# A change to a kernel

A Trainium2 kernel in raw Bass. Each change is traced through the code before it is run; then its result is given, and at the end why.

## The inputs

From the reference program:

~~~python
kernel_name = 'mk_gnn_ffn_d1_gnn_r8_28f693'
~~~

The reference program's inputs, by name, type and shape:

~~~text
x: float32 [6250, 256]
src: int32 [100000]
dst: int32 [100000]
edge_type_500: int32 [100000]
L0_gnn_relation_emb: float32 [500, 256]
L0_gnn_msg_w: float32 [4, 64, 64]
L0_gnn_msg_b: float32 [4, 64]
L0_gnn_upd_w: float32 [4, 64, 64]
L0_gnn_upd_b: float32 [4, 64]
L0_gnn_gate_w: float32 [1, 256]
L0_gnn_gate_b: float32 [1]
L0_ffn_Wr: float32 [256, 8]
L0_ffn_br: float32 [8]
L0_ffn_W1: float32 [8, 256, 256]
L0_ffn_b1: float32 [8, 256]
L0_ffn_g1: float32 [8, 256]
L0_ffn_be1: float32 [8, 256]
L0_ffn_m1: float32 [8, 256]
L0_ffn_v1: float32 [8, 256]
L0_ffn_W2: float32 [8, 256, 256]
L0_ffn_b2: float32 [8, 256]
L0_ffn_g2: float32 [8, 256]
L0_ffn_be2: float32 [8, 256]
L0_ffn_m2: float32 [8, 256]
L0_ffn_v2: float32 [8, 256]
L0_ffn_Wo: float32 [8, 256, 256]
L0_ffn_bo: float32 [8, 256]
~~~

## The kernel

This version passes the check below. Parts that the changes do not touch are left out, as marked.

~~~python
from contextlib import ExitStack
from math import ceil, sqrt
import numpy as np
import concourse.bass as bass
from concourse import mybir
P = 128
D = 256
DX = 260
NE = 8
W = 64
SB = 4
SE = SB * P
# ... lines 13 to 23 left out
    nt = -(-n // P)
# ... lines 25 to 47 left out
def build(nc, a, out, n, e, nrel):
    fp32, f32r, i32, bf16 = mybir.dt.float32, mybir.dt.float32r, mybir.dt.int32, mybir.dt.bfloat16
    ALU, ACT, AX = mybir.AluOpType, mybir.ActivationFunctionType, mybir.AxisListType
    NT, NSB, GROUPS, END, STEP, LOOP = sizes(n, e)
    NG = len(GROUPS)
# ... lines 53 to 56 left out
    T = 2 * P
# ... lines 58 to 61 left out
    origin = [t0 * P for t0, w in GROUPS]
    wide = [w * P for t0, w in GROUPS]
# ... lines 64 to 71 left out
    with ctx:
        def sb(name, shape, dt=fp32):
            return ctx.enter_context(nc.sbuf_tensor(name, shape, dt))
        def sem(name):
            return ctx.enter_context(nc.semaphore(name))
        WX = 3 * NE * 2 * D
        big = sb("big", [P, max(WX, NT * DX)])
        wts = big[:, 0:WX].rearrange("p (e j k d) -> p e j k d", j=3, e=NE, k=2)
# ... lines 80 to 85 left out
        tb = sb("tb", [RT, 3, TC * P], i32)
        OH = sb("OH", [RT, 2, 4, P], f32r)
        iota_t = sb("iota_t", [RT, 4])
        src = sb("src", [P, NB], i32)
        typ = sb("typ", [P, NB], i32)
        dloc = sb("dloc", [P, NB])
        base_i = sb("base_i", [1, NSB], i32)
        S = sb("S", [P, 2, SB, W])
        carry = sb("carry", [M3, 2, 3, T])
        aT = sb("aT", [M3, 3, T])
        acc = sb("acc", [P, 3, 2, D])
        hgA = sb("hgA", [P, 2, D])
        hgB = sb("hgB", [P, 2, D])
        hxT = sb("hxT", [P, 2, T])
        hT = sb("hT", [P, 2, T])
        h1 = sb("h1", [P, 2, 2, T])
# ... lines 102 to 112 stand in the diff
        zb = sb("zb", [P, 512], bf16)
        eps = sb("eps", [P, 1])
        mean = sb("mean", [P, NT])
        rstd = sb("rstd", [P, NT])
        nmr = sb("nmr", [P, NT])
        ssum, ssq, dsr, hsc, hbi = (hgB[:, 1, i * NT:(i + 1) * NT] for i in range(5))
        small = sb("small", [P, 16])
        flag = sb("flag", [P, 4])
        flag_i = sb("flag_i", [1, 1], i32)
        dd = sb("dd", [P, 2])
        st = sb("st", [P, 2, 6])
        mv = sb("mv", [P, 2, 2])
        rs = sb("rs", [P, 2])
# ... lines 126 to 133 stand in the diff
        g_R, g_dsti, g_ix, g_dwin, g_S = (Rflat[:, lo:hi] for lo, hi in zip([0] + cut[:-1], cut))
        g_dsti = g_dsti.bitcast(i32)
        g_ix = [g_ix[:, s * SB:(s + 1) * SB].bitcast(i32) for s in range(2)]
        g_S = g_S.rearrange("p (b w) -> p b w", b=SB)
        hflat = H[:, :, :].rearrange("p a b -> p (a b)")
        at = [0]
        def part(words):
            at[0] += words
            assert at[0] <= NH * SB * DX
            return hflat[:, at[0] - words:at[0]]
        oh_lo = [part(HB * LO // 2).bitcast(bf16).rearrange("p (c b) -> p c b", b=HB) for i in range(2)]
        oh_hi = [part(HB * HI // 2).bitcast(bf16).rearrange("p (c b) -> p c b", b=HB) for i in range(2)]
        oh_at = at[0] - HB * HI
        iota_cb = part(HB * IC // 2).bitcast(bf16).rearrange("p (c b) -> p c b", b=HB)
        dst_i = part(NB).bitcast(i32)
        lo_b = S[:, :, :, :].rearrange("p a b c -> p (a b c)")[:, 0:NB // 2].bitcast(bf16)
        hi_b = hT[:, :, :].rearrange("p a b -> p (a b)")[:, 0:NB // 2].bitcast(bf16)
        lo_i = hflat[:, 0:NB].bitcast(i32)
        hi_i = hflat[:, NB:2 * NB].bitcast(i32)
        assert 2 * NB <= oh_at + HB * HI // 2
        rext = part(4 * DX).rearrange("p (k c) -> p k c", k=4)
        rel = h1[:, :, :, :].rearrange("p a b c -> p (a b c)").rearrange("p (k c) -> p k c", k=4)
        h2flat = h2[:, :, :, :].rearrange("p a b c -> p (a b c)")
        gwb = h2flat[:, 0:D + 1]
        rprod = Rflat[:, 0:4 * D].rearrange("p (k c) -> p k c", k=4)
        bn = h2flat[:, 2 * D:2 * D + 20 * NE].rearrange("p (l q c) -> p l q c", l=2, q=5)
        ones0 = h2flat[0:1, 3 * D:3 * D + P]
        half = hgB[0:LO, 0, 0:P]
# ... lines 162 to 167 stand in the diff
        lrow = aT[0:1, :, :].rearrange("p a b -> p (a b)")[:, NSB:2 * NSB]
        brow = aT[0:1, :, :].rearrange("p a b -> p (a b)")[:, 2 * NSB:3 * NSB]
        sq = hgA[:, 0, :]
        gbc = gwb[:, D:D + 1]
        gate = small[:, 4:8]
        egate = small[:, 8:12]
        mb = small[:, 12:14]
        AGG = ctx.enter_context(nc.psum_tensor("agg", [P, 3, 512], fp32))
        Zp = ctx.enter_context(nc.psum_tensor("z", [P, ZS, 512], fp32))
        PR = ctx.enter_context(nc.psum_tensor("pr", [P, 512], fp32))
        Yp = ctx.enter_context(nc.psum_tensor("y", [P, 2, 512], fp32))
        ps_bins = Yp[0:LO, 0, 0:HI]
        ps_deg = Yp[:, 0, 256:256 + NT]
        ps_base = Yp[:, 1, 0:NSB]
        ps_flag = Yp[0:1, 1, 256:256 + P]
        XC = 7 if NT % 7 == 0 else 1
        XN = NT // XC
        XD = (4 * XN + 6) // 7
        HIT = NB // (2 * HB)
        ld_src, ld_dst, ld_rel, ld_typ, ld_bn, ld_cl, ld_rt = (sem(x) for x in
            ("ld_src", "ld_dst", "ld_relations", "ld_typ", "ld_bn", "ld_clifford", "ld_router"))
        ld_x = [sem(f"ld_xall{c}") for c in range(XC)]
        ld_w = [sem(f"ld_expert{i}") for i in range(NE)]
        x_ld = [sem(f"x_loaded{i}") for i in range(3)]
        gh = [sem(f"h_gathered{i}") for i in range(NH)]
# ... lines 193 to 199 stand in the diff
        oh_t, rel_full, rh_done, rl_done = (sem(x) for x in ("type_onehots", "relations_read", "r_high", "r_low"))
        iotas, consts, pool_own, dloc_done, z_row = (sem(x) for x in
            ("iotas", "consts", "startup_pool", "dloc_done", "zero_row"))
        gsum, gexp, gated, r_ready = (sem(x) for x in ("gate_sum", "gate_exp", "gated", "r_ready"))
        stats, ln_sd, ds_in, ds_sd, hsc_ready, hs_dve, hs_act = (sem(x) for x in
            ("stats", "ln_sd", "ds_in", "ds_sd", "h_scales", "h_scaled_dve", "h_scaled_act"))
        bn_in, bn_sd, bn_done, cl_ready, w2_mm, w2_out = (sem(x) for x in
            ("bn_in", "bn_sd", "bn_done", "clifford_ready", "w2_mm", "w2_copied"))
        bins, oh_done, oh_used, base_mm, flag_in, flag_t, flag_done = (sem(x) for x in
            ("bins", "onehots_done", "onehots_used", "base_mm", "flag_in", "flag_turned", "flag_done"))
        tab_r, tab_h = sem("r_table_stored"), sem("h_table_stored")
        z_dve, z_act = sem("startup_dve"), sem("startup_act")
        z_full, z_free, y_full, y_free = (sem(x) for x in ("z_full", "z_free", "y_full", "y_free"))
        hx_ready, h_ready, at_ready, carried = (sem(x) for x in ("hx_ready", "h_ready", "sums_ready", "carried"))
        dd_sd, var_in, var_sd, sm_in, sm_exp, wg_ready = (sem(x) for x in
            ("dd_sd", "var_in", "var_sd", "sm_in", "sm_exp", "wg_ready"))
        out_ready, out_st, own = sem("out_ready"), sem("out_stored"), sem("vector_own")
        g_idx, g_prod, g_mm, g_dst, issued = (sem(x) for x in
            ("g_idx", "g_products", "g_summed", "g_dst", "superblocks_issued"))
        g_gath = [sem(f"g_gathered{g}") for g in range(NG)]
# ... lines 220 to 225 left out
        Z_GROUP, Y_GROUP = 2 * NE + 2, NE + 6
# ... lines 227 to 233 left out
        EARLY = ("s0", "s1", "s2", "s3")
# ... lines 235 to 240 left out
                general()
            with eng.Else():
                fast()
        with nc.Block() as block:
            @block.sync
            def _(sp):
                sp.dma_start(src[:, :], a["src"]).then_inc(ld_src, 16)
                sp.dma_start(dst_i, a["dst"]).then_inc(ld_dst, 16)
                sp.dma_start(typ[:, :], a["typ"]).then_inc(ld_typ, 16)
                for c in range(XC):
                    sp.dma_start(xall[:, c * XN:(c + 1) * XN, 0:D], a["x"][:, c * XN:(c + 1) * XN, :]).then_inc(ld_x[c], 16)
                    if c == 0:
# ... lines 253 to 259 stand in the diff
                sp.dma_start(bo4, a["bo"]).then_inc(ld_rt, 16)
                def load_x(g):
                    t0, w = GROUPS[g]
                    sp.dma_start(acc[:, g % 3, 0:w, :], a["x"][:, t0:t0 + w, :]).then_inc(x_ld[g % 3], 16)
                def load_types(c):
                    for lo, hi in RT_PARTS:
                        sp.dma_start(tb[lo:hi, c % 3, :], a["typ_row"][c, :].partition_broadcast(hi - lo)).then_inc(tb_ld[c % 3], 16)
                for c in range(min(3, NTC)):
                    load_types(c)
                for g in range(min(3, NG)):
                    load_x(g)
                hv = htab.rearrange("(t p) c -> p t c", p=P)
                for c in range(XC):
                    sp.wait_ge(hs_dve, c + 1)
                    sp.wait_ge(hs_act, c + 1)
                    sp.dma_start(hv[:, c * XN:(c + 1) * XN, :], xall[:, c * XN:(c + 1) * XN, :]).then_inc(tab_h, 16)
                sp.wait_ge(tab_h, 16 * XC)
                for i in range(NE):
                    if i:
                        sp.wait_ge(gh[min(i, early_h) - 1], 64)
                    sp.dma_start(wts[:, i, :, :, :].rearrange("p j k d -> p (j k d)"), a["w"][i, :, :]).then_inc(ld_w[i], 16)
                stored = 0
                for g, (t0, w) in enumerate(GROUPS):
                    sp.wait_ge(out_ready, g + 1)
                    rows = min(n, (t0 + w) * P) - t0 * P
                    full = rows // P
                    if full:
                        sp.dma_start(out[t0 * P:(t0 + full) * P, :].rearrange("(t p) d -> p t d", p=P),
                                     acc[:, g % 3, 0:full, :]).then_inc(out_st, 16)
                        stored += 16
                    if rows > full * P:
                        sp.dma_start(out[(t0 + full) * P:t0 * P + rows, :], acc[0:rows - full * P, g % 3, full, :]).then_inc(out_st, 16)
                        stored += 16
                    if g + 3 < NTC:
                        sp.wait_ge(oh_t, TC * (g + 1))
                        load_types(g + 3)
                    if g + 3 < NG:
                        sp.wait_ge(out_st, stored)
                        load_x(g + 3)
                sp.wait_ge(out_st, stored)
                for i in range(3):
                    sp.wait_ge(tb_ld[i], 32 * len(range(i, NTC, 3)))
                assert NG + 3 >= NTC
            @block.gpsimd
            def _(pool):
                pool.iota(iota_w[:, :], pattern=[[1, T]], base=0, channel_multiplier=0,
                          allow_small_or_imprecise_dtypes=True).then_inc(iotas, 1)
                pool.memset(rext[0:RT, :, D:DX], 0.0).then_inc(pool_own, 1)
                pool.wait_ge(pool_own, 1)
                pool.memset(rext[0:RT, :, D + 1:D + 2], 1.0)
                pool.memset(zrow, 0.0).then_inc(z_row, 1)
                pool.memset(xall[:, :, D:DX], 0.0).then_inc(pool_own, 1)
                pool.wait_ge(pool_own, 2)
                pool.memset(xall[:, :, D + 1:D + 2], 1.0).then_inc(consts, 1)
                pool.memset(eps[:, :], LN_EPS)
                pool.memset(km[:, :, D + 1:D + 2], 0.0)
                pool.memset(W2T[:, :, D:D + 1], 0.0).then_inc(w2_zero, 1)
                pool.memset(zb[:, :], 0.0)
                pool.memset(ones0, 1.0)
                pool.memset(half, 0.0)
# ... lines 320 to 325 stand in the diff
                pool.affine_select(out=half, in_=half, compare_op=ALU.not_equal, fill=1.0,
                                   base=LO, pattern=[[-1, P]], channel_multiplier=1)
                pool.affine_select(out=ident[:, :], in_=ident[:, :], compare_op=ALU.not_equal, fill=1.0,
                                   base=0, pattern=[[-1, P]], channel_multiplier=1).then_inc(consts, 1)
                pool.wait_ge(ld_dst, 16)
                pool.tensor_copy(dloc[:, :], dst_i).then_inc(dloc_done, 1)
                pool.wait_ge(ld_cl, 48)
                pool.tensor_copy(km[:, :, D:D + 1].rearrange("p k o -> p (k o)"), mb).then_inc(cl_ready, 1)
                turned_signs = 1
                for b, q in NEG:
                    kb = km[(b % 2) * 64:(b % 2) * 64 + 64, b // 2, q * 64:q * 64 + 64]
                    us = UT[(q % 2) * 64:(q % 2) * 64 + 64, q // 2, b:D:4]
                    for w_ in (kb, us):
                        pool.wait_ge(cl_ready, turned_signs)
                        pool.tensor_scalar(w_, w_, -1.0, None, ALU.mult).then_inc(cl_ready, 1)
# ... lines 341 to 385 left out
            def _(act):
                s_ = nc.scalar
                count = [0]
                def link(ins):
                    count[0] += 1
                    ins.then_inc(z_act, 1)
                    act.wait_ge(z_act, count[0])
                for lo, hi in RT_PARTS:
                    act.dma_start(rel[lo:hi, :, :], a["rel"][lo:hi, :, :]).then_inc(ld_rel, 16)
                act.dma_start(gwb[0:RT, :], a["gw"].partition_broadcast(RT)).then_inc(ld_rel, 16)
                def sums_of(c):
                    act.wait_ge(ld_x[c], 16)
                    for t in range(c * XN, (c + 1) * XN):
                        link(s_.activation(sq, xall[:, t, 0:D], ACT.Copy, accum_out=ssum[:, t:t + 1]))
# ... lines 400 to 416 left out
                for t in range(NT):
                    link(s_.activation(sq, xall[:, t, 0:D], ACT.Square, bias=mean[:, t:t + 1],
# ... lines 419 to 438 left out
                def zero():
                    s_.activation(AGG[0:M3, :, :], zb[0:M3, :].unsqueeze(1).to_broadcast([M3, 3, 512]), ACT.Copy).then_inc(zeroed, 1)
# ... lines 441 to 444 left out
                def carry_act(g):
# ... lines 446 to 449 left out
                    copy(carry[:, (g + 1) % 2, :, 0:wide[g + 1]], AGG[0:M3, :, w_:w_ + wide[g + 1]]).then_inc(carried, 1)
                    act.wait_ge(carried, g + 1)
                    zero()
                def program(z):
# ... lines 454 to 457 left out
                    def norm_act(g):
                        t0, nt = GROUPS[g]
                        act.wait_ge(x_ld[g % 3], 16 * (g // 3 + 1))
                        for t in range(nt):
                            last = s_.activation(hgA[:, t, :], acc[:, g % 3, t, :], ACT.Identity,
                                                 bias=nmr[:, t0 + t:t0 + t + 1], scale=rstd[:, t0 + t:t0 + t + 1])
                        last.then_inc(hx_ready, 1)
                    def hx_act(g):
                        z_ = full()
                        copy(hxT[:, :, 0:wide[g]], z_[:, :, 0:wide[g]]).then_inc(z_free, 1)
                    def x2_act(g):
                        t0, nt = GROUPS[g]
# ... lines 470 to 476 left out
                    def soft_act(g):
                        t0, nt = GROUPS[g]
# ... lines 479 to 487 left out
                    def ffn(g, hook):
                        for s in range(NE + 2):
                            if s < NE:
                                layer(0, s, h1[:, s % 2, :, :], wide[g])
                            if 0 < s <= NE:
# ... lines 493 to 495 left out
                def fast():
# ... lines 497 to 503 left out
                    for g in range(NG):
                        def hook(p):
                            if g + 1 == NG:
                                return
                            if p == "s0":
# ... lines 509 to 535 left out
            def _(pe):
                pe.wait_ge(cl_ready, 1 + 2 * len(NEG))
                for m in range(3):
                    for k in range(2):
                        last = pe.matmul(AGG[0:M3, m, 0:D], km[:, k, m * M3:(m + 1) * M3], UT[:, k, :],
# ... lines 541 to 558 left out
                def program(z, y):
# ... lines 560 to 567 left out
                    def turn(h, nt):
                        o, no = z_slot()
                        for k in range(2):
                            for t in range(nt):
                                last = pe.transpose(o[:, k, t * P:(t + 1) * P], h[:, t, k * P:(k + 1) * P], ident[:, :])
                        last.then_inc(z_full, 1)
                        return no
                    turned, normed = [0], [0]
                    def hx_pe(g, nt):
                        pe.wait_ge(hx_ready, g + 1)
                        turned[0] = turn(hgA, nt)
                    def ux_pe(g, nt):
                        pe.wait_ge(z_free, turned[0] + ZS)
# ... lines 581 to 587 stand in the diff
                        for t in range(nt):
                            o, no = y_slot()
                            for m in range(3):
                                last = pe.matmul(o[:, 0:D + 1], aT[:, m, t * P:(t + 1) * P], W2T[:, m, :], start=m == 0, stop=m == 2)
                            last.then_inc(y_full, 1)
                    def ht_pe(g, nt):
                        pe.wait_ge(h_ready, g + 1)
                        normed[0] = turn(hgB, nt)
                    def router_pe(g, nt):
                        pe.wait_ge(z_free, normed[0] + ZS)
                        o, no = y_slot()
                        for t in range(nt):
                            for k in range(2):
                                last = pe.matmul(o[:, t * NE:(t + 1) * NE], hT[:, k, t * P:(t + 1) * P], wr[:, k, :],
                                                 start=k == 0, stop=k == 1)
                        last.then_inc(y_full, 1)
                    def ffn(g, nt, hook, fresh=False):
# ... lines 605 to 613 left out
                        for s in range(NE + 2):
                            if s < NE:
                                if fresh:
                                    pe.wait_ge(ld_w[s], 16)
                                layer(w1, hT, s, done1)
                            if 0 < s <= NE:
                                pe.wait_ge(z_free, done1[s - 1] + ZS)
                                layer(w2, h1[:, (s - 1) % 2, :, :], s - 1, done2)
                            if s == 1:
                                pe.wait_ge(wg_ready, g + 1)
                                o, no_w = y_slot()
                                for t in range(nt):
                                    last = pe.transpose(o[0:4 * NE, t * P:(t + 1) * P], wg4[:, t, :, :].bitcast(fp32).rearrange("p q e -> p (q e)"), ident[:, :])
                                last.then_inc(y_full, 1)
                            if s == 3:
# ... lines 629 to 635 stand in the diff
                                pe.wait_ge(z_free, done2[e_] + ZS)
                                o, no = y_slot()
                                for t in range(nt):
                                    for k in range(2):
                                        last = pe.matmul(o[:, t * D:(t + 1) * D], h2[:, e_ % 2, k, t * P:(t + 1) * P],
                                                         wo[:, e_, k, :], start=k == 0, stop=k == 1)
                                last.then_inc(y_full, 1)
                            hook(f"s{s}")
                    return hx_pe, ux_pe, x2_pe, ht_pe, router_pe, ffn
                def sb_pe(J, j):
                    col = pe.value_load(base_i[0:1, ds(J, 1)], min_val=0, max_val=512 - W)
                    pe.wait_ge(prod, J + 1)
                    if not isinstance(J, int) or J + 1 < NSB:
# ... lines 649 to 661 left out
                def ready(pe):
                    pe.wait_ge(w2_out, 1)
                    pe.wait_ge(ld_rt, 64)
                    pe.wait_ge(zeroed, 1)
                def group(steps, g, nt, nxt, last_nxt, early, late, g0):
                    hx_pe, ux_pe, x2_pe, ht_pe, router_pe, ffn = steps
                    def hook(p):
                        if p == "s1" and nxt:
                            hx_pe(g + 1, nxt)
                        if p == "s2" and nxt:
                            ux_pe(g + 1, nxt)
# ... lines 673 to 675 left out
                        if p == "s4" and nxt:
                            x2_pe(g + 1, nxt)
                        if p == "s5" and nxt and not last_nxt:
                            pe.wait_ge(zeroed, g + 3)
                        if p == "s7" and nxt:
                            ht_pe(g + 1, nxt)
                        if p == "s8" and nxt:
                            router_pe(g + 1, nxt)
# ... lines 684 to 687 left out
                def fast():
# ... lines 689 to 692 left out
                    tiles = [w for t0, w in GROUPS] + [0, 0]
# ... lines 694 to 722 left out
                def general():
# ... lines 724 to 726 left out
                    for g in range(NG):
                        pe.wait_ge(zeroed, g + 1)
                        with pe.Fori(0, NSB) as J:
                            pe.wait_ge(g_prod, J + (g * NSB + 1))
                            for b in range(SB):
                                for m in range(3):
                                    last = pe.matmul(AGG[0:M3, m, 0:T], H[:, 0, b * DX + m * M3:b * DX + (m + 1) * M3],
                                                     g_S[:, b, :], start=False, stop=True, skip_group_check=True)
                            last.then_inc(g_mm, 1)
                        nt = GROUPS[g][1]
# ... lines 737 to 744 left out
            def _(dve):
                v = nc.vector
                count = [0]
                def link(ins):
                    count[0] += 1
                    ins.then_inc(z_dve, 1)
                    dve.wait_ge(z_dve, count[0])
                v.memset(ps_bins, 0.0).then_inc(oh_done, 1)
                dve.wait_ge(iotas, 1)
                v.tensor_copy(iota_cb, iota_w[:, 0:IC].unsqueeze(2).to_broadcast([P, IC, HB]))
                dve.wait_ge(ld_src, 16)
                v.tensor_scalar(lo_i, src[:, :], LO - 1, None, ALU.bitwise_and)
                link(v.tensor_scalar(hi_i, src[:, :], 6, None, ALU.logical_shift_right))
# ... lines 758 to 760 left out
                link(v.tensor_tensor(rprod[0:RT, :, :], rel[0:RT, :, :], gwb[0:RT, 0:D].unsqueeze(1).to_broadcast([RT, 4, D]), ALU.mult))
                link(v.reduce_sum(gate[0:RT, :], rprod[0:RT, :, :], AX.X))
                v.tensor_scalar(gate[0:RT, :], gate[0:RT, :], gbc[0:RT, :], None, ALU.add).then_inc(gsum, 1)
                dve.wait_ge(bins, 1)
                dve.sem_inc(oh_used, 2)
                def onehots(lo, hi):
                    if lo == hi:
                        return
                    with dve.Fori(lo, hi) as i:
                        for h in range(2):
                            dve.wait_ge(oh_used, i * 2 + h + 1)
                            for oh, part_, m in ((oh_hi[h], hi_b, HI), (oh_lo[h], lo_b, LO)):
                                last = v.tensor_tensor(oh, iota_cb[:, 0:m, :],
                                                       part_[:, ds(i * (2 * HB) + h * HB, HB)].unsqueeze(1).to_broadcast([P, m, HB]),
                                                       ALU.is_equal)
# ... lines 776 to 779 left out
                link(v.tensor_scalar(egate[0:RT, :], egate[0:RT, :], 1.0, None, ALU.add))
# ... lines 781 to 789 left out
                v.tensor_tensor(nmr[:, :], mean[:, :], rstd[:, :], ALU.mult).then_inc(nm_ready, 1)
                dve.wait_ge(ds_sd, 1)
                link(v.reciprocal(dsr, dsr))
                link(v.tensor_tensor(hsc, rstd[:, :], dsr, ALU.mult))
                v.tensor_tensor(hbi, mean[:, :], hsc, ALU.mult).then_inc(hsc_ready, 1)
# ... lines 795 to 797 left out
                for t in range(NT):
                    if t % XN < XD:
                        last = v.tensor_scalar(xall[:, t, 0:D], xall[:, t, 0:D], hsc[:, t:t + 1], hbi[:, t:t + 1],
                                               ALU.mult, ALU.add)
# ... lines 802 to 804 left out
                v.tensor_tensor(RL[:, :, :], rext[0:RT, :, :], RH[:, :, :].bitcast(fp32), ALU.subtract).then_inc(rl_done, 1)
                dve.wait_ge(ld_bn, 16)
                v.tensor_scalar(bns[:, :, 0, :], bn[:, :, 4, :], BN_EPS, None, ALU.add).then_inc(bn_in, 1)
# ... lines 808 to 812 left out
                link(v.memset(flag[:, :], 0.0))
                link(v.tensor_tensor(brow, dloc[0:1, 0:NB:SB], orow, ALU.subtract))
                v.tensor_scalar(base_i[:, :], brow, 0.0, float(512 - W), ALU.max, ALU.min)
                link(v.tensor_tensor(lrow, brow, lrow, ALU.subtract))
# ... lines 817 to 820 left out
                link(v.tensor_tensor(d4, d4, ps_base.unsqueeze(2).to_broadcast([P, NSB, SB]), ALU.subtract))
                v.reduce_max(flag[:, 0:1], dloc[:, :], AX.X)
                link(v.tensor_reduce(flag[:, 1:2], dloc[:, :], AX.X, ALU.min))
                link(v.tensor_scalar(flag[:, 0:1], flag[:, 0:1], float(1 - W), None, ALU.add))
                link(v.scalar_tensor_tensor(out=flag[:, 0:1], in0=flag[:, 1:2], scalar=-1.0, in1=flag[:, 0:1],
                                            op0=ALU.mult, op1=ALU.max))
                link(v.tensor_tensor(flag[0:1, 0:1], flag[0:1, 0:1], flag[0:1, 2:3], ALU.max))
                v.scalar_tensor_tensor(out=flag[0:1, 0:1], in0=flag[0:1, 3:4], scalar=-1.0, in1=flag[0:1, 0:1],
                                       op0=ALU.mult, op1=ALU.max).then_inc(flag_in, 1)
                dve.wait_ge(flag_t, 1)
                link(v.reduce_max(flag[0:1, 2:3], ps_flag, AX.X))
                v.tensor_copy(flag_i[:, :], flag[0:1, 2:3]).then_inc(flag_done, 1)
                dve.wait_ge(bn_sd, 1)
                link(v.reciprocal(bns[:, :, 0, :], bns[:, :, 0, :]))
                link(v.tensor_tensor(bns[:, :, 0, :], bns[:, :, 0, :], bn[:, :, 1, :], ALU.mult))
                link(v.tensor_tensor(bns[:, :, 1, :], bn[:, :, 0, :], bn[:, :, 3, :], ALU.subtract))
                link(v.tensor_tensor(bns[:, :, 1, :], bns[:, :, 1, :], bns[:, :, 0, :], ALU.mult))
                v.tensor_tensor(bns[:, :, 1, :], bns[:, :, 1, :], bn[:, :, 2, :], ALU.add).then_inc(bn_done, 1)
                dve.wait_ge(w2_mm, 1)
                dve.wait_ge(w2_zero, 1)
                v.tensor_copy(W2T[:, 2, D:D + 1], ident[0:M3, M3 - 1:M3])
                v.tensor_copy(W2T[:, :, 0:D], AGG[0:M3, :, 0:D]).then_inc(w2_out, 1)
# ... lines 843 to 863 stand in the diff
                        dve.wait_ge(carried, g)
                    v.tensor_tensor(aT[:, :, 0:wide[g]], AGG[0:M3, :, 0:wide[g]], carry[:, g % 2, :, 0:wide[g]], ALU.add).then_inc(at_ready, 1)
                def program(y):
                    marks = [0]
                    def link(ins):
                        marks[0] += 1
                        ins.then_inc(own, 1)
                        dve.wait_ge(own, marks[0])
                    def full():
                        i, no = y.next()
                        dve.wait_ge(y_full, no)
                        return Yp[:, i, :], no
                    def ux_dve(g):
# ... lines 877 to 883 stand in the diff
                        nt = GROUPS[g][1]
                        held = []
                        for t in range(nt):
                            held.append(full())
                            last = v.tensor_scalar(dd[:, t:t + 1], held[t][0][:, D:D + 1], 1.0, None, ALU.max)
                        last.then_inc(dd_in, 1)
                        dve.wait_ge(dd_sd, g + 1)
                        link(v.reciprocal(dd[:, 0:nt], dd[:, 0:nt]))
                        for t, (b, no) in enumerate(held):
                            x_ = acc[:, g % 3, t, :]
                            v.scalar_tensor_tensor(out=x_, in0=b[:, 0:D], scalar=dd[:, t:t + 1], in1=x_,
                                                   op0=ALU.mult, op1=ALU.add).then_inc(y_free, 1)
                        dve.wait_ge(y_free, no + YS)
                        for t in range(nt):
                            last = v.bn_stats(st[:, t, :], acc[:, g % 3, t, :])
                        link(last)
                        for t in range(nt):
                            last = v.bn_aggr(mv[:, t, :], st[:, t, :])
                        link(last)
                        v.tensor_scalar(rs[:, 0:nt], mv[:, 0:nt, 1:2].rearrange("p t o -> p (t o)"), LN_EPS, None, ALU.add).then_inc(var_in, 1)
                        dve.wait_ge(var_sd, g + 1)
                        link(v.reciprocal(rs[:, 0:nt], rs[:, 0:nt]))
                        for t in range(nt):
                            last = v.tensor_scalar(hgB[:, t, :], acc[:, g % 3, t, :], mv[:, t, 0:1], rs[:, t:t + 1], ALU.subtract, ALU.mult)
                        last.then_inc(h_ready, 1)
                    def soft_dve(g):
                        nt = GROUPS[g][1]
                        l_ = lg[:, 0:nt, :]
                        b, no = full()
                        v.tensor_tensor(l_, b[:, 0:nt * NE].rearrange("p (t e) -> p t e", e=NE),
                                        br_all[:, :].unsqueeze(1).to_broadcast([P, nt, NE]), ALU.add).then_inc(y_free, 1)
                        dve.wait_ge(y_free, no + YS)
                        link(v.reduce_max(mx[:, 0:nt], l_, AX.X))
                        v.tensor_tensor(l_, l_, mx[:, 0:nt].unsqueeze(2).to_broadcast([P, nt, NE]), ALU.subtract).then_inc(sm_in, 1)
                    def weights_dve(g):
                        nt = GROUPS[g][1]
                        l_ = lg[:, 0:nt, :]
                        dve.wait_ge(sm_exp, g + 1)
                        link(v.reduce_sum(mx[:, 0:nt], l_, AX.X))
                        link(v.reciprocal(mx[:, 0:nt], mx[:, 0:nt]))
                        link(v.tensor_tensor(wg[:, 0:nt, :], l_, mx[:, 0:nt].unsqueeze(2).to_broadcast([P, nt, NE]), ALU.mult))
                        twice = wg[:, 0:nt, :].unsqueeze(2).to_broadcast([P, nt, 2, NE])
                        link(v.tensor_copy(wg4[:, 0:nt, 0:2, :], twice))
                        v.tensor_tensor(wg4[:, 0:nt, 2:4, :], twice, wg4[:, 0:nt, 0:2, :].bitcast(fp32), ALU.subtract).then_inc(wg_ready, 1)
                    def ffn(g, hook):
                        nt = GROUPS[g][1]
                        last_acc = None
                        for s in range(NE + 2):
                            if s == 1:
                                b, no = full()
                                v.tensor_copy(wT[:, 0:nt * P], b[0:4 * NE, 0:nt * P]).then_inc(y_free, 1)
                            if s == 3:
                                b, no = full()
                                x_ = acc[:, g % 3, 0:nt, :].rearrange("p t d -> p (t d)")
                                dve.wait_ge(y_free, last_acc + YS)
                                v.tensor_tensor(x_, x_, b[:, 0:nt * D], ALU.add).then_inc(y_free, 1)
                                last_acc = no
                            if s > 1:
# ... lines 942 to 946 left out
                                for t in range(nt):
                                    last = v.scalar_tensor_tensor(out=acc[:, g % 3, t, :], in0=b[:, t * D:(t + 1) * D],
                                                                  scalar=wg[:, t, e_:e_ + 1], in1=acc[:, g % 3, t, :],
                                                                  op0=ALU.mult, op1=ALU.add)
                                last.then_inc(y_free, 1)
                                last_acc = no
                            if s == NE + 1:
# ... lines 954 to 957 left out
                def types_dve(J):
# ... lines 959 to 965 left out
                    v.tensor_tensor(OH[:, J % 2, :, :], tb[:, c % 3, at_:at_ + P].unsqueeze(1).to_broadcast([RT, 4, P]),
                                    iota_t[:, :].unsqueeze(2).to_broadcast([RT, 4, P]), ALU.is_equal).then_inc(oh_t, 1)
                def sb_dve(J):
                    if J >= NSB:
                        return
                    if J > 1:
                        dve.wait_ge(mm, J - 1)
                    v.tensor_tensor(S[:, J % 2, :, :], dloc[:, J * SB:(J + 1) * SB].unsqueeze(2).to_broadcast([P, SB, W]),
                                    iota_w[:, 0:W].unsqueeze(1).to_broadcast([P, SB, W]), ALU.is_equal)
                    types_dve(J + 1)
                    dve.wait_ge(gr[J % NR], 16 * GB * (J // NR + 1))
                    dve.wait_ge(gh[J % NH], 64 * (J // NH + 1))
                    cut = GB * DX
                    v.tensor_tensor(H[:, J % NH, 0:cut], H[:, J % NH, 0:cut], R[:, J % NR, :], ALU.mult)
                    dve.wait_ge(rel_full, J + 1)
                    v.tensor_tensor(H[:, J % NH, cut:cut + 258], H[:, J % NH, cut:cut + 258], PR[:, 0:258], ALU.mult).then_inc(prod, 1)
# ... lines 982 to 988 stand in the diff
                        sb_dve(J + 1)
                    sums(0, (mm, END[0]))
                    x2_dve(0)
                    if NG > 1:
                        late = shares(1, 0)
                        for i in range(4):
                            if i == 3:
                                soft_dve(0)
                                weights_dve(0)
                            for J in late[i]:
                                sb_dve(J + 1)
                    else:
                        soft_dve(0)
                        weights_dve(0)
                    for g in range(NG):
                        nxt = g + 1 < NG
# ... lines 1005 to 1012 stand in the diff
                                for J in early[EARLY.index(p)]:
                                    sb_dve(J + 1)
                            if p == "s3" and nxt:
                                sums(g + 1, (mm, END[g + 1]))
                            if p == "s4" and nxt:
                                x2_dve(g + 1)
                            if p == "s8" and nxt:
                                soft_dve(g + 1)
                            if p == "s9" and nxt:
                                weights_dve(g + 1)
                            if p in LATE and late:
                                for J in late[LATE.index(p)]:
                                    sb_dve(J + 1)
                        ffn(g, hook)
                def general():
                    ux_dve, x2_dve, soft_dve, weights_dve, ffn = program(Ring(YS))
                    dve.sem_inc(oh_t, TC * NTC)
                    dve.wait_ge(g_dst, 16)
                    v.tensor_copy(dloc[:, :], g_dsti).then_inc(bn_done, 1)
                    dve.wait_ge(bn_done, 2)
                    for g in range(NG):
                        with dve.Fori(0, NSB) as J:
                            dve.wait_ge(g_mm, J + (g * NSB + 1))
                            for s, t in enumerate((src, typ)):
                                last = v.tensor_copy(g_ix[s], t[:, ds(J * SB, SB)])
                            last.then_inc(g_idx, 1)
                            v.tensor_scalar(g_dwin, dloc[:, ds(J * SB, SB)], float(-origin[g]), None, ALU.add).then_inc(bn_done, 1)
                            dve.wait_ge(bn_done, J + (g * NSB + 3))
                            v.tensor_tensor(g_S, g_dwin.unsqueeze(2).to_broadcast([P, SB, T]),
# ... lines 1042 to 1048 stand in the diff
                        x2_dve(g)
                        soft_dve(g)
                        weights_dve(g)
                        ffn(g, lambda p: None)
                branches(dve, fast, general)
def layout(x, src, dst, edge_type_500, L0_gnn_relation_emb, L0_gnn_msg_w, L0_gnn_msg_b, L0_gnn_upd_w,
           L0_gnn_upd_b, L0_gnn_gate_w, L0_gnn_gate_b, **f):
    n, e, nrel = x.shape[0], src.shape[0], L0_gnn_relation_emb.shape[0]
    nt, nsb, *_ = sizes(n, e)
    nb = nsb * SB
    def cols(v, fill):
        v = np.asarray(v)
        o = np.full(nb * P, fill, v.dtype)
        o[:e] = v
        return np.ascontiguousarray(o.reshape(nb, P).T)
    dst = np.asarray(dst)
    x = np.asarray(x)
    xp = np.zeros((nt * P, D), x.dtype)
    xp[:n] = x
    xp = np.ascontiguousarray(xp.reshape(nt, P, D).transpose(1, 0, 2))
    at = ((0, 1, 2, 3), (1, 0, 3, 2), (2, 3, 0, 1), (3, 2, 1, 0))
    mw, uw = np.asarray(L0_gnn_msg_w), np.asarray(L0_gnn_upd_w)
    km = np.concatenate([np.concatenate([mw[i] for i in row], 1) for row in at], 0)
    u = np.concatenate([np.concatenate([uw[i] for i in row], 1) for row in at], 0)
    ut = u.T.reshape(D, 4, 64).transpose(0, 2, 1).reshape(D, D)
    g = {k[len("L0_ffn_"):]: np.asarray(v) for k, v in f.items()}
    bn = np.stack([np.stack([g[k + str(l)].reshape(NE * 2, P).T for k in ("b", "g", "be", "m", "v")], 1) for l in (1, 2)], 1)
    row = np.full((-(-nsb // TC) * TC, SB, P), nrel, np.asarray(edge_type_500).dtype)
    row.reshape(-1)[:e] = np.asarray(edge_type_500)
    return {
        "typ_row": np.ascontiguousarray(row[:, SB - 1, :]).reshape(-1, TC * P),
        "x": xp, "src": cols(src, n), "typ": cols(edge_type_500, nrel), "dst": cols(dst, dst[-1]),
# ... lines 1081 to 1087 stand in the diff
def kernel(**inputs):
    import concourse.bacc as bacc
    from concourse.bass_utils import run_bass_kernel_spmd
    data, n, e, nrel = layout(**inputs)
    nc = bacc.Bacc("TRN2", target_bir_lowering=False, num_devices=1)
    arrays = {f"in_{k}": np.ascontiguousarray(v) for k, v in data.items()}
    aps = {k[3:]: nc.dram_tensor(k, v.shape, mybir.dt.from_np(v.dtype), kind="ExternalInput").ap() for k, v in arrays.items()}
    out = nc.dram_tensor("out", (n, D), mybir.dt.float32, kind="ExternalOutput").ap()
    build(nc, aps, out, n, e, nrel)
    r = run_bass_kernel_spmd(nc, [arrays], core_ids=[0])
    return r.results[0]["out"]
~~~

## The check

Each version is built for the chip and then run in the instruction-level simulator with its race detector on. The run must end, and the outputs must be finite and agree with the reference within bounds. A version can fail by a data race, a semaphore race, a deadlock, NaN or inf, wrong values, a read of memory that it has not written, or a refusal by the build. The simulator fills memory that was never written with NaN and refuses most reads of bytes that still belong to an earlier tile.

## Change 1, to the kernel above

~~~diff
--- before.py
+++ after.py
@@ -102,11 +102,12 @@
         h2 = sb("h2", [P, 2, 2, T])
         UT = sb("UT", [P, 2, D])
         W2T = sb("W2T", [M3, 3, D + 1])
-        ub_all = sb("ub_all", [P, D])
         br_all = sb("br_all", [P, NE])
         wr = sb("wr", [P, 2, NE])
-        BO = sb("BO", [4 * NE, D], f32r)
-        wT = sb("wT", [4 * NE, T], f32r)
+        BO_UB = sb("BO_UB", [4 * NE + 2, D], f32r)
+        wT_ones = sb("wT_ones", [4 * NE + 2, T], f32r)
+        BO, UB = BO_UB[0:4 * NE, :], BO_UB[4 * NE:4 * NE + 2, :]
+        wT, ones2 = wT_ones[0:4 * NE, :], wT_ones[4 * NE:4 * NE + 2, 0:P]
         bns = sb("bns", [P, 2, 2, NE * 2])
         ident = sb("ident", [P, P])
         iota_w = sb("iota_w", [P, T])
@@ -126,8 +127,9 @@
         mx = sb("mx", [P, 2])
         wg = sb("wg", [P, 2, NE])
         wg4 = sb("wg4", [P, 2, 4, NE], f32r)
-        row_b = sb("row_b", [4 * NE, 3])
-        row_i = sb("row_i", [4 * NE, 1], i32)
+        row_b = sb("row_b", [4 * NE + 2, 3])
+        row_i = sb("row_i", [4 * NE + 2, 1], i32)
+        pair_b, pair_i = row_b[4 * NE:4 * NE + 2, :], row_i[4 * NE:4 * NE + 2, :]
         lg = sb("lg", [P, 2, NE])
         Rflat = R[:, :, :].rearrange("p a b -> p (a b)")
         cut = [SB * DX, SB * DX + NB, SB * DX + NB + 2 * SB, SB * DX + NB + 3 * SB, SB * DX + NB + 3 * SB + SB * T]
@@ -162,6 +164,8 @@
         deg_lo = hgB[0:LO, 0, P:P + HI]
         bo4 = carry[0:4 * NE, 1, 0, :]
         bo_lo = carry[0:4 * NE, 1, 1, :]
+        ub2 = carry[4 * NE:4 * NE + 2, 1, 2, :]
+        ub_lo = carry[4 * NE:4 * NE + 2, 1, 1, :]
         km = part(2 * (D + 2)).rearrange("p (k c) -> p k c", k=2)
         zrow = hxT[0:1, :, :].rearrange("p a b -> p (a b)")[:, 0:DX]
         orow = aT[0:1, :, :].rearrange("p a b -> p (a b)")[:, 0:NSB]
@@ -193,7 +197,6 @@
         gr = [sem(f"r_gathered{i}") for i in range(NR)]
         prod, mm = sem("products"), sem("superblocks_summed")
         w2_zero, zeroed, dd_in, row_ready = (sem(x) for x in ("w2_column", "sums_zeroed", "dd_in", "row_ready"))
-        ub_added = sem("ub_added")
         nm_in, nm_ready = sem("nm_in"), sem("nm_ready")
         deg_bins, deg_mm = sem("deg_bins"), sem("deg_mm")
         tb_ld = [sem(f"types_loaded{i}") for i in range(3)]
@@ -253,7 +256,7 @@
                         sp.dma_start(km[:, :, 0:D], a["km"].rearrange("(k p) d -> p k d", p=P)).then_inc(ld_cl, 16)
                         sp.dma_start(UT[:, :, :], a["ut"].rearrange("(k p) d -> p k d", p=P)).then_inc(ld_cl, 16)
                         sp.dma_start(mb, a["mb"]).then_inc(ld_cl, 16)
-                sp.dma_start(ub_all[:, :], a["ub"].partition_broadcast(P)).then_inc(ld_rt, 16)
+                sp.dma_start(ub2, a["ub"]).then_inc(ld_rt, 16)
                 sp.dma_start(bn, a["bn"]).then_inc(ld_bn, 16)
                 sp.dma_start(wr[:, :, :], a["wr"].rearrange("(k p) d -> p k d", p=P)).then_inc(ld_rt, 16)
                 sp.dma_start(br_all[:, :], a["br"].partition_broadcast(P)).then_inc(ld_rt, 16)
@@ -320,6 +323,7 @@
                 pool.memset(ident[:, :], 0.0).then_inc(pool_own, 1)
                 pool.iota(iota_t[:, :], pattern=[[RT, 4]], base=0, channel_multiplier=1,
                           allow_small_or_imprecise_dtypes=True)
+                pool.memset(pair_b[:, 0:1], 1.0)
                 pool.iota(row_i[:, :], pattern=[[0, 1]], base=0, channel_multiplier=1).then_inc(row_ready, 1)
                 pool.memset(carry[:, 0, :, :], 0.0)
                 pool.wait_ge(pool_own, 3)
@@ -581,7 +585,8 @@
                         o, no = y_slot()
                         for t in range(nt):
                             for k in range(2):
-                                last = pe.matmul(o[:, t * D:(t + 1) * D], hxT[:, k, t * P:(t + 1) * P], UT[:, k, :], start=k == 0, stop=k == 1)
+                                pe.matmul(o[:, t * D:(t + 1) * D], hxT[:, k, t * P:(t + 1) * P], UT[:, k, :], start=k == 0, stop=False)
+                            last = pe.matmul(o[:, t * D:(t + 1) * D], ones2, UB, start=False, stop=True)
                         last.then_inc(y_full, 1)
                     def x2_pe(g, nt):
                         pe.wait_ge(at_ready, g + 1)
@@ -629,7 +634,7 @@
                                 pe.wait_ge(y_free, no_w + YS)
                                 o, no = y_slot()
                                 for t in range(nt):
-                                    last = pe.matmul(o[:, t * D:(t + 1) * D], wT[:, t * P:(t + 1) * P], BO[:, :], start=True, stop=True)
+                                    last = pe.matmul(o[:, t * D:(t + 1) * D], wT[:, t * P:(t + 1) * P], BO, start=True, stop=True)
                                 last.then_inc(y_full, 1)
                             if s > 1:
                                 e_ = s - 2
@@ -843,21 +848,25 @@
                 dve.wait_ge(bn_done, 1)
                 dve.wait_ge(ld_rt, 64)
                 dve.wait_ge(row_ready, 1)
-                v.tensor_copy(BO[:, :], bo4)
-                link(v.tensor_scalar(row_i[:, :], row_i[:, :], NE, None, ALU.bitwise_and))
-                link(v.tensor_copy(row_b[:, 0:1], row_i[:, :]))
-                v.tensor_scalar(row_b[:, 1:2], row_b[:, 0:1], 0.0, None, ALU.is_equal)
-                link(v.tensor_scalar(row_b[:, 2:3], row_b[:, 0:1], 0.0, None, ALU.is_gt))
-                link(v.tensor_tensor(bo_lo, bo4, BO[:, :].bitcast(fp32), ALU.subtract))
-                link(v.tensor_scalar(bo_lo, bo_lo, row_b[:, 2:3], None, ALU.mult))
-                link(v.scalar_tensor_tensor(out=BO[:, :], in0=BO[:, :].bitcast(fp32), scalar=row_b[:, 1:2], in1=bo_lo,
+                v.tensor_copy(UB, ub2)
+                v.tensor_copy(ones2, pair_b[:, 0:1].to_broadcast([2, P]))
+                link(v.tensor_scalar(pair_i, pair_i, 1, None, ALU.bitwise_and))
+                link(v.tensor_copy(pair_b[:, 1:2], pair_i))
+                link(v.tensor_tensor(ub_lo, ub2, UB.bitcast(fp32), ALU.subtract))
+                link(v.tensor_scalar(ub_lo, ub_lo, pair_b[:, 1:2], None, ALU.mult))
+                link(v.tensor_scalar(pair_b[:, 2:3], pair_b[:, 1:2], 0.0, None, ALU.is_equal))
+                link(v.scalar_tensor_tensor(out=UB, in0=UB.bitcast(fp32), scalar=pair_b[:, 2:3], in1=ub_lo,
+                                            op0=ALU.mult, op1=ALU.add))
+                v.tensor_copy(BO, bo4)
+                link(v.tensor_scalar(row_i[0:4 * NE, :], row_i[0:4 * NE, :], NE, None, ALU.bitwise_and))
+                link(v.tensor_copy(row_b[0:4 * NE, 0:1], row_i[0:4 * NE, :]))
+                v.tensor_scalar(row_b[0:4 * NE, 1:2], row_b[0:4 * NE, 0:1], 0.0, None, ALU.is_equal)
+                link(v.tensor_scalar(row_b[0:4 * NE, 2:3], row_b[0:4 * NE, 0:1], 0.0, None, ALU.is_gt))
+                link(v.tensor_tensor(bo_lo, bo4, BO.bitcast(fp32), ALU.subtract))
+                link(v.tensor_scalar(bo_lo, bo_lo, row_b[0:4 * NE, 2:3], None, ALU.mult))
+                link(v.scalar_tensor_tensor(out=BO, in0=BO.bitcast(fp32), scalar=row_b[0:4 * NE, 1:2], in1=bo_lo,
                                             op0=ALU.mult, op1=ALU.add))
                 dve.sem_inc(y_free, YS)
-                def add_ub(g):
-                    nt = GROUPS[g][1]
-                    x_ = acc[:, g % 3, 0:nt, :]
-                    dve.wait_ge(hx_ready, g + 1)
-                    v.tensor_tensor(x_, x_, ub_all[:, :].unsqueeze(1).to_broadcast([P, nt, D]), ALU.add).then_inc(ub_added, 1)
                 def sums(g, need):
                     dve.wait_ge(*need)
                     if g:
@@ -877,7 +886,7 @@
                         nt = GROUPS[g][1]
                         b, no = full()
                         x_ = acc[:, g % 3, 0:nt, :].rearrange("p t d -> p (t d)")
-                        dve.wait_ge(ub_added, g + 1)
+                        dve.wait_ge(hx_ready, g + 1)
                         v.tensor_tensor(x_, x_, b[:, 0:nt * D], ALU.add).then_inc(y_free, 1)
                         dve.wait_ge(y_free, no + YS)
                     def x2_dve(g):
@@ -982,7 +991,6 @@
                 def fast():
                     ux_dve, x2_dve, soft_dve, weights_dve, ffn = program(Ring(YS))
                     types_dve(0)
-                    add_ub(0)
                     ux_dve(0)
                     sb_dve(0)
                     for J in range(END[0]):
@@ -1005,8 +1013,6 @@
                         early = shares(g + 1, 1) if nxt else None
                         late = shares(g + 2, 0) if g + 2 < NG else None
                         def hook(p):
-                            if p == "s0" and nxt:
-                                add_ub(g + 1)
                             if p == "s2" and nxt:
                                 ux_dve(g + 1)
                             if p in EARLY and nxt:
@@ -1042,7 +1048,6 @@
                                             iota_w[:, :].unsqueeze(1).to_broadcast([P, SB, T]), ALU.is_equal)
                             dve.wait_ge(g_gath[g], J * 128 + 128)
                             v.tensor_tensor(H[:, 0, :], H[:, 0, :], g_R, ALU.mult).then_inc(g_prod, 1)
-                        add_ub(g)
                         ux_dve(g)
                         dve.wait_ge(g_mm, (g + 1) * NSB + 1)
                         v.tensor_copy(aT[:, :, 0:wide[g]], AGG[0:M3, :, 0:wide[g]]).then_inc(at_ready, 1)
@@ -1081,7 +1086,7 @@
         "rel": np.asarray(L0_gnn_relation_emb).reshape(4, nrel // 4, D).transpose(1, 0, 2),
         "gw": np.concatenate([np.asarray(L0_gnn_gate_w).reshape(64, 4).T.reshape(D), np.asarray(L0_gnn_gate_b)]),
         "km": km, "ut": ut, "mb": np.asarray(L0_gnn_msg_b).reshape(2, P).T,
-        "ub": np.asarray(L0_gnn_upd_b).T.reshape(D),
+        "ub": np.tile(np.asarray(L0_gnn_upd_b).T.reshape(1, D), (2, 1)),
         "bn": bn, "wr": g["Wr"], "br": g["br"], "bo": np.tile(g["bo"], (4, 1)),
         "w": np.stack([g[k].reshape(NE, 2, P, D) for k in ("W1", "W2", "Wo")], 1).transpose(0, 3, 1, 2, 4).reshape(NE, P, 6 * D),
     }, n, e, nrel
~~~

### Trace

**Step 1. The hunks.**
- H1: `ub_all` goes. `BO_UB` [34, 256] and `wT_ones` [34, 256] (f32r) hold `BO`, `wT` on partitions 0–31 and `UB` [2, 256], `ones2` [2, 128] on partitions 32–33.
- H2: `row_b`, `row_i` grow to 34 partitions; `pair_b`, `pair_i` are rows 32–33.
- H3: `ub2` = `carry[32:34, 1, 2, :]`, `ub_lo` = `carry[32:34, 1, 1, :]`.
- H4: semaphore `ub_added` goes.
- H5: the DMA of `ub` now fills `ub2`, still +16 on `ld_rt`.
- H6: `pool.memset(pair_b[:, 0:1], 1.0)` before the iota of `row_i`.
- H7: `ux_pe` gets a third matmul `ones2, UB` per tile in the Yp slot.
- H8: `BO[:, :]` becomes `BO`.
- H9: the vector engine builds `UB` and `ones2` before `BO`; `add_ub` goes.
- H10: `ux_dve` waits on `hx_ready` instead of `ub_added`.
- H11–H13: the three calls of `add_ub` go.
- H14: the host tiles `ub` to (2, 256).

**Step 2. Shapes and the load (H1–H3, H5, H14).** `T` = 256 = `D`, so `ub2` is [2, 256] fp32, matching the host array, with no cast in the DMA. `ld_rt` still gets `ub`, `wr`, `br`, `bo`: 4 × 16 = 64, the value both waits use. `M3` is defined in lines left out; three blocks `b * DX + m * M3` inside 260 columns and `km` of width 258 point to 86, so partitions 32–33 exist. `ub_lo` is disjoint from `bo_lo` by partition. SBUF shrinks by the 1 KiB row of `ub_all`.

**Step 3. Legality.** All new vector operands start at partition 32: `UB`, `ub2`, `ub_lo`, `ones2`, `pair_b`, `pair_i`. The Trainium skill, "VectorE: DVE Perf Modes", states that the back end refuses `tensor_tensor` and `scalar_tensor_tensor` whose SBUF inputs start on different partitions; here they agree. The new matmul has `lhsT` [2, 128] and `rhs` [2, 256], both at partition 32, a legal row position, output [128, 256] fp32 within one bank. Both operands are f32r and last written by vector instructions with f32r output.

**Step 4. The constant one (H6).** Who writes `pair_b[:, 0:1]` before `tensor_copy(ones2, ...)` reads it? The pool memset, which carries no increment. The next pool instruction, the iota, increments `row_ready`, and the vector engine runs `dve.wait_ge(row_ready, 1)` first. Partitions 32–33 belong to one Q7 core in both instructions, and the iota now covers them (34 rows), so that core does the memset before its share of the iota. The iota writes 32 and 33 into `pair_i`. The wait on `row_ready` covers both.

**Step 5. The vector chain for `UB` (H9).** After `ld_rt` ≥ 64:
- `tensor_copy(UB, ub2)` and `tensor_copy(ones2, ...)` have no link; the third instruction links, and the vector queue is strict FIFO. The first reader of `UB` comes two links later.
- `pair_i & 1` gives 0, 1; `pair_b[:, 1:2]` = 0.0, 1.0.
- `ub_lo` = `ub` − round(`ub`), times (0, 1): row 32 zero, row 33 the remainder.
- `pair_b[:, 2:3]` = (1, 0), linked before its use as scalar.
- `UB` row 32 = round(`ub`), row 33 = remainder.

With `ones2` all ones, each output row gains round(`ub`) + remainder ≈ `ub`. The `BO` chain is confined to rows 0–31, so `pair_b` and `pair_i` are not overwritten. The `wT` write `wT[:, 0:nt * P]` touches partitions 0–31 only, leaving `ones2` intact.

**Step 6. Does the tensor engine read `UB` only after it is built?** The new matmul follows `o, no = y_slot()`. The vector engine executes `dve.sem_inc(y_free, YS)` after the last link of the `BO` chain, which is after all links of the `UB` chain. The body of `y_slot` is left out. The printed waits `y_free, no + YS` and the initial credit of `YS` show that slot number `no` needs `y_free` ≥ `no`: the first needs 1, which only that `sem_inc` supplies. `ux_pe(0)` therefore starts after `UB` and `ones2` are final.

**Step 7. Reuse of `carry[:, 1]`.** `carry_act(0)` writes `carry[:, 1, :, ...]` over `ub2` and `ub_lo`. Are their reads finished? They precede the reads of `bo4` and `bo_lo` in the same linked chain, all before `types_dve(0)`, `sb_dve` and `sums(0)`. The sums being carried need `prod` from `sb_dve`, issued after that chain. The wait inside `carry_act` before that write is left out. The memset `carry[:, 0, :, :]` is the other half.

**Step 8. Accumulation flags (H7), `nt` = 2.** One bank, columns 0–255 and 256–511.
- t=0: k=0 start (clears the bank's bits, writes 0–255), k=1 adds, bias matmul adds, stop.
- t=1: k=0 start clears the bits again, data in 0–255 stays; writes 256–511, k=1 adds, bias adds, stop.

The Trainium skill, "PSUM — Partial Sum Buffer", states that a first matmul clears bits and not data, and group t=0 is complete by then. With `nt` = 1 only t=0 runs. `y_full` still gets one increment per call, on the last matmul.

**Step 9. Bank conflict between row tiles?** The same page warns that two TensorE writes from different row tiles of one tiling mode into one bank and quadrant collide. The bias matmul has K=2 at partition 32, a row tile at row 32. Its neighbours are the k=1 matmul before and the k=0 matmul of the next t after, both K=128 from partition 0, which occupy all rows including 32–63. They share a row group, so they are not disjoint tiles of one mode. The two bias matmuls use the same tile and have two full matmuls between them. After the last one comes a layer, `sb_pe` or `x2_pe`, into another bank or behind a slot wait. The condition of the warning is not met. How the detector treats mixed tile sizes the Trainium skill does not say.

**Step 10. Removed `add_ub` (H10–H13).** It held one wait, `hx_ready` ≥ g+1, and the increment of `ub_added`. `ux_dve` now waits on `hx_ready` ≥ g+1 itself before writing `acc[:, g % 3]`. `norm_act(g)` increments it after waiting for `x_ld` and reading `acc`, so the load and the read precede the write. g=0 waits for 1, g=3 for 4 (slot 0 again), the last for NG. No user of `ub_added` or `ub_all` remains. Nothing blocks earlier than before: `full()` already implies `hx_pe(g)`. The sum x + hx·U + ub is unchanged up to rounding.

**Step 11. Weighing.** No fault certain on any schedule was found. Possible ones, in order: a refusal of the fp32-plus-f32r group or the two-row operand at partition 32, then a row-tile bank conflict reported for the bias matmul. The riskiest new access is `pe.matmul(o[...], ones2, UB, start=False, stop=True)`; its reads are closed by `dve.sem_inc(y_free, YS)` and its writes by the slot waits and, among its neighbours, by overlap of row groups. The version is expected to pass.

Verdict before the run: it passes the check (chance of passing: 66 in 100).

### Result

The version failed with a data race.

~~~text
RaceCondition: Serialization hazard (Pool instruction with Q7 core 2 writing SBUF partitions 32-47 then Pool instruction with Q7 core 0 writing SBUF partitions 32-47): the earlier instruction is Pool instruction #19 and engine Pool is only synchronized with Pool instructions through #10 when the current instruction issues; two Q7 cores both reading, or both writing, the same 16 SBUF partitions at the same time can corrupt data and hang the Pool engine (seen on trn2 hardware). Make the Pool engine wait for the earlier instruction's completion before it issues the current one.
Earlier instruction:
I-305 :  PL Iota out=[dt.float32@iota_t_set:[[4, 125], [1, 4]]] pattern=[[125, 4]] base=0 channel_multiplier=1 
Current instruction:
I-306 :  PL Memset out=[dt.float32@row_b_set+96:[[3, 2], [1, 1]]] mode=Const constant=1065353216 
~~~

## Trying a fix

The message names two adjacent Pool instructions. The earlier, #19 (I-305), is the iota of `iota_t` over 125 partitions from partition 0, so its core 2 writes partitions 32-47. The current one, I-306, is the added `pool.memset(pair_b[:, 0:1], 1.0)`: `row_b_set+96` is 32 rows of 3, and its 2 rows start at partition 32. Cores are counted from the operand's start, so core 0 writes 32-47. No wait separates them; Pool is synchronized only through #10. Step 4 placed both on one core, which is wrong. A repair must either wait for the earlier writes or use the same core for these partitions. Starting the memset at partition 0 does the latter, for the iota of `row_i` behind it as well. One wait before the memset would leave that second pair open.

~~~diff
--- before.py
+++ after.py
@@ -324,5 +324,5 @@
                 pool.iota(iota_t[:, :], pattern=[[RT, 4]], base=0, channel_multiplier=1,
                           allow_small_or_imprecise_dtypes=True)
-                pool.memset(pair_b[:, 0:1], 1.0)
+                pool.memset(row_b[:, 0:1], 1.0)
                 pool.iota(row_i[:, :], pattern=[[0, 1]], base=0, channel_multiplier=1).then_inc(row_ready, 1)
                 pool.memset(carry[:, 0, :, :], 0.0)
~~~

All three neighbouring instructions now start at partition 0, so core 2 writes partitions 32-47 in each. The ones also fill rows 0-31 of `row_b[:, 0:1]`, which the vector engine overwrites only after `row_ready`, and before reading them. No count or space total changes. What remains is what the first run may have hidden: the f32r matmul with two rows at partition 32, inside an fp32 group, could be reported as a row-tile conflict. Chance of passing: 80 in 100.

The patched version passed the check.

The run confirms that the build and the race detector accept the start at partition 0 and the two-row matmul; the patched version was not run on a chip. It cures the fault without a wait, at the cost of 32 extra rows written. "A repair must either wait" is too narrow: another engine could write the ones. "Step 4 placed both on one core" is false of the `iota_t` pair: it compared the memset with the `row_i` iota. In the patched memset and the `row_i` iota, core 2 writes only partitions 32-33, since both cover 34 rows; only the `iota_t` iota fills 32-47.

## Why change 1 failed

The rule comes from the message: two Q7 cores must not both write, or both read, the same 16 partitions at once, even at different bytes. The Trainium skill, "GPSIMD Engine Reference", says consecutive Pool instructions are no barrier between cores. Before the change no wait protected these lines. The memsets and iotas there all started at partition 0, so each core kept its own partitions. The message reports corruption and hangs on trn2; a chip run was not made.

The trace in hindsight. Step 4 went wrong: "Partitions 32–33 belong to one Q7 core in both instructions". It assumed a fixed core-to-partition map for an operand starting at partition 32, and it looked only at the following iota of `row_i`, never at the preceding one of `iota_t`. The printed code gave a sign: every other Pool instruction in that unwaited run starts at partition 0, while the `NEG` loop, whose slices of `kb` and `us` can start at 64, stands behind `pool.wait_ge(cl_ready, turned_signs)`. The closing claim that `row_ready` "covers both" for VectorE is not refuted: the iota completes only when all eight cores are done, and core 0 takes its share of the iota after the memset. The two faults ranked in step 11 did not appear: the patch leaves the bias matmul alone, and the patched version builds and passes in the simulator. Step 11 was also wrong to call the bias matmul the riskiest new access, and its list left out the Pool memset.

To carry over. When a change adds a Pool compute instruction or moves the start partition of its operand, work out which Q7 core serves which partitions, counting from that start, and compare with the Pool instructions before and after it that no wait on completion separates from it. If a different core writes (or reads) the same group of 16 partitions that this instruction writes (or reads), the two can overlap in time, even in different tensors. Operands with the same start partition keep the same cores.
